# Mean layer pipeline: transposes split from the gather matmuls, steps of all engines re-staggered, shorter x load lead

A Trainium2 kernel in raw Bass, reviewed for correctness before it was run.

## The reference

~~~python
import numpy as np
import jax
import jax.numpy as jnp
def _softmax(x, axis=-1):
    return jax.nn.softmax(x, axis=axis)
def _gelu(x):
    return jax.nn.gelu(x, approximate=True)
def _silu(x):
    return jax.nn.silu(x)
def _sigmoid(x):
    return jax.nn.sigmoid(x)
def _layernorm(x, axis=-1, eps=1e-05):
    m = jnp.mean(x, axis=axis, keepdims=True)
    v = jnp.var(x, axis=axis, keepdims=True)
    return (x - m) / jnp.sqrt(v + eps)
def _scatter_add(tgt, idx, src, axis=0):
    return tgt.at[idx].add(src)
def _segment_sum(src, seg, n):
    return jax.ops.segment_sum(src, seg, n)
kernel_name = 'mk_gnn_resnorm_d4_gnn_r64_590b6a'
def setup_inputs(seed: int=0):
    np.random.seed(seed)
    _w = jnp.asarray
    def _rec_inputs():
        import jax
        import jax.numpy as jnp
        _gk = jax.random.key(seed)
        x = -0.0002117 + 1 * jax.random.normal(jax.random.fold_in(_gk, 1), (50000, 256), jnp.float32)
        src = jax.random.randint(jax.random.fold_in(_gk, 2), (25000,), 0, 50000, jnp.int32)
        dst = jax.random.randint(jax.random.fold_in(_gk, 3), (25000,), 0, 50000, jnp.int32)
        _o = jnp.argsort(dst, stable=True)
        src = src[_o]
        dst = dst[_o]
        edge_type_16 = jax.random.randint(jax.random.fold_in(_gk, 13), (25000,), 0, 16, jnp.int32)
        edge_type_24 = jax.random.randint(jax.random.fold_in(_gk, 14), (25000,), 0, 24, jnp.int32)
        edge_weight = jax.random.uniform(jax.random.fold_in(_gk, 15), (25000,), jnp.float32, 0.0, 1)
        return (x, src, dst, edge_type_16, edge_type_24, edge_weight)
    x, src, dst, edge_type_16, edge_type_24, edge_weight = _rec_inputs()
    def _L0_gnn_setup():
        import jax, jax.numpy as jnp
        import numpy as np
        N = 100000
        E = 50000
        F = 256
        O = 256
        EPS = 1e-05
        key = jax.random.key(seed)
        k0, k1, k2, k3, k4 = jax.random.split(key, 5)
        x = jax.random.normal(k0, (N, F), dtype=jnp.float32)
        edge_row = jax.random.randint(k1, (E,), 0, N, dtype=jnp.int32)
        edge_col = jax.random.randint(k2, (E,), 0, N, dtype=jnp.int32)
        edge_weight = jax.random.uniform(k3, (E,), dtype=jnp.float32)
        bound = float(np.sqrt(6.0 / (O + 2 * F)))
        W = jax.random.uniform(k4, (O, 2 * F), minval=-bound, maxval=bound, dtype=jnp.float32)
        gamma = jnp.ones((O,), dtype=jnp.float32)
        beta = jnp.zeros((O,), dtype=jnp.float32)
        return {'x': x, 'W': W, 'gamma': gamma, 'beta': beta, 'edge_weight': edge_weight, 'edge_row': edge_row, 'edge_col': edge_col}
    _L0_gnn_all = _L0_gnn_setup()
    _L0_gnn_in = {k: v for k, v in _L0_gnn_all.items() if k in ('W', 'gamma', 'beta')}
    del _L0_gnn_all
    def _L1_gnn_setup():
        import jax, jax.numpy as jnp
        import numpy as np
        NUM_BLOCKS = 64
        def rgcn_layer(x, src, dst, edge_type, W, root, bias):
            N, d = x.shape
            xj = x[src]
            out0 = x @ root + bias
            def body(out, inputs):
                r, Wr = inputs
                mask = (edge_type == r).astype(x.dtype)
                s = jax.ops.segment_sum(xj * mask[:, None], dst, num_segments=N)
                cnt = jax.ops.segment_sum(mask, dst, num_segments=N)
                h = s / jnp.maximum(cnt, 1.0)[:, None]
                hb = h.reshape(N, NUM_BLOCKS, d // NUM_BLOCKS)
                out = out + jnp.einsum('nbi,bio->nbo', hb, Wr).reshape(N, d)
                return (out, None)
            R = W.shape[0]
            out, _ = jax.lax.scan(body, out0, (jnp.arange(R), W))
            return out
        key = jax.random.key(seed)
        ks = jax.random.split(key, 9)
        N, d, R, E = (50000, 256, 16, 12500)
        db = d // NUM_BLOCKS
        return {'node_emb': jax.random.normal(ks[0], (N, d), jnp.float32), 'edge_index': jax.random.randint(ks[1], (2, E), 0, N), 'edge_type': jax.random.randint(ks[2], (E,), 0, R), 'W1': jax.random.normal(ks[3], (R, NUM_BLOCKS, db, db), jnp.float32) * 0.1, 'root1': jax.random.normal(ks[4], (d, d), jnp.float32) * 0.05, 'bias1': jnp.zeros((d,), jnp.float32), 'W2': jax.random.normal(ks[5], (R, NUM_BLOCKS, db, db), jnp.float32) * 0.1, 'root2': jax.random.normal(ks[6], (d, d), jnp.float32) * 0.05, 'bias2': jnp.zeros((d,), jnp.float32)}
    _L1_gnn_all = _L1_gnn_setup()
    _L1_gnn_in = {k: v for k, v in _L1_gnn_all.items() if k in ('W1', 'root1', 'bias1', 'W2', 'root2', 'bias2')}
    del _L1_gnn_all
    def _L2_gnn_setup():
        import jax, jax.numpy as jnp
        import numpy as np
        N_ENT, N_REL, C, E = (100000, 24, 256, 300000)
        key = jax.random.key(seed)
        k1, k2, k3, k4, k5, k6 = jax.random.split(key, 6)
        return {'entity_emb': jax.random.normal(k1, (N_ENT, C), dtype=jnp.float32) * 0.1, 'relation_emb': jax.random.normal(k2, (N_REL, C), dtype=jnp.float32) * 0.1, 'fc_w': jax.random.normal(k3, (C, 2 * C), dtype=jnp.float32) * 0.05, 'fc_b': jax.random.normal(k4, (C,), dtype=jnp.float32) * 0.01, 'edge_index': jax.random.randint(k5, (2, E), 0, N_ENT, dtype=jnp.int32), 'edge_type': jax.random.randint(k6, (E,), 0, N_REL, dtype=jnp.int32), 'n_hops': 2}
    _L2_gnn_all = _L2_gnn_setup()
    _L2_gnn_in = {k: v for k, v in _L2_gnn_all.items() if k in ('relation_emb', 'fc_w', 'fc_b')}
    del _L2_gnn_all
    def _L3_gnn_setup():
        import jax, jax.numpy as jnp
        import numpy as np
        N_NODES = 100000
        N_EDGES = 50000
        DIM = 256
        LEAKY_SLOPE = 0.2
        EPS = 1e-12
        key = jax.random.key(seed)
        ks = jax.random.split(key, 8)
        embeddings = jax.random.normal(ks[0], (N_NODES, DIM), dtype=jnp.float32)
        edge_src = jax.random.randint(ks[1], (N_EDGES,), 0, N_NODES, dtype=jnp.int32)
        edge_dst = jax.random.randint(ks[2], (N_EDGES,), 0, N_NODES, dtype=jnp.int32)
        edge_val = jax.random.uniform(ks[3], (N_EDGES,), dtype=jnp.float32) / 32.0
        scale = 1.0 / np.sqrt(DIM)
        W1 = jax.random.normal(ks[4], (DIM, DIM), dtype=jnp.float32) * scale
        b1 = jax.random.normal(ks[5], (DIM,), dtype=jnp.float32) * 0.01
        W2 = jax.random.normal(ks[6], (DIM, DIM), dtype=jnp.float32) * scale
        b2 = jax.random.normal(ks[7], (DIM,), dtype=jnp.float32) * 0.01
        return {'embeddings': embeddings, 'edge_src': edge_src, 'edge_dst': edge_dst, 'edge_val': edge_val, 'W1': W1, 'b1': b1, 'W2': W2, 'b2': b2}
    _L3_gnn_all = _L3_gnn_setup()
    _L3_gnn_in = {k: v for k, v in _L3_gnn_all.items() if k in ('W1', 'b1', 'W2', 'b2')}
    del _L3_gnn_all
    return {'x': x, 'src': src, 'dst': dst, 'edge_type_16': edge_type_16, 'edge_type_24': edge_type_24, 'edge_weight': edge_weight, 'L0_gnn_W': _L0_gnn_in['W'], 'L0_gnn_gamma': _L0_gnn_in['gamma'], 'L0_gnn_beta': _L0_gnn_in['beta'], 'L1_gnn_W1': _L1_gnn_in['W1'], 'L1_gnn_root1': _L1_gnn_in['root1'], 'L1_gnn_bias1': _L1_gnn_in['bias1'], 'L1_gnn_W2': _L1_gnn_in['W2'], 'L1_gnn_root2': _L1_gnn_in['root2'], 'L1_gnn_bias2': _L1_gnn_in['bias2'], 'L2_gnn_relation_emb': _L2_gnn_in['relation_emb'], 'L2_gnn_fc_w': _L2_gnn_in['fc_w'], 'L2_gnn_fc_b': _L2_gnn_in['fc_b'], 'L3_gnn_W1': _L3_gnn_in['W1'], 'L3_gnn_b1': _L3_gnn_in['b1'], 'L3_gnn_W2': _L3_gnn_in['W2'], 'L3_gnn_b2': _L3_gnn_in['b2']}
def reference(x, src, dst, edge_type_16, edge_type_24, edge_weight, L0_gnn_W, L0_gnn_gamma, L0_gnn_beta, L1_gnn_W1, L1_gnn_root1, L1_gnn_bias1, L1_gnn_W2, L1_gnn_root2, L1_gnn_bias2, L2_gnn_relation_emb, L2_gnn_fc_w, L2_gnn_fc_b, L3_gnn_W1, L3_gnn_b1, L3_gnn_W2, L3_gnn_b2):
    import jax
    import jax.numpy as jnp
    def _L0_gnn_ref(x, W, gamma, beta, edge_weight, edge_row, edge_col):
        import jax, jax.numpy as jnp
        import numpy as np
        N = 100000
        E = 50000
        F = 256
        O = 256
        EPS = 1e-05
        agg = jax.ops.segment_sum(edge_weight[:, None] * x[edge_col], edge_row, num_segments=x.shape[0])
        support = jnp.concatenate([agg, x], axis=1)
        out = support @ W.T
        mu = jnp.mean(out, axis=-1, keepdims=True)
        var = jnp.mean(jnp.square(out - mu), axis=-1, keepdims=True)
        out = (out - mu) * jax.lax.rsqrt(var + EPS) * gamma + beta
        return jax.nn.relu(out)
    def _L1_gnn_ref(node_emb, edge_index, edge_type, W1, root1, bias1, W2, root2, bias2):
        import jax, jax.numpy as jnp
        import numpy as np
        NUM_BLOCKS = 64
        def rgcn_layer(x, src, dst, edge_type, W, root, bias):
            N, d = x.shape
            xj = x[src]
            out0 = x @ root + bias
            def body(out, inputs):
                r, Wr = inputs
                mask = (edge_type == r).astype(x.dtype)
                s = jax.ops.segment_sum(xj * mask[:, None], dst, num_segments=N)
                cnt = jax.ops.segment_sum(mask, dst, num_segments=N)
                h = s / jnp.maximum(cnt, 1.0)[:, None]
                hb = h.reshape(N, NUM_BLOCKS, d // NUM_BLOCKS)
                out = out + jnp.einsum('nbi,bio->nbo', hb, Wr).reshape(N, d)
                return (out, None)
            R = W.shape[0]
            out, _ = jax.lax.scan(body, out0, (jnp.arange(R), W))
            return out
        src, dst = (edge_index[0], edge_index[1])
        x = jax.nn.relu(rgcn_layer(node_emb, src, dst, edge_type, W1, root1, bias1))
        x = rgcn_layer(x, src, dst, edge_type, W2, root2, bias2)
        return x
    def _L2_gnn_ref(entity_emb, relation_emb, fc_w, fc_b, edge_index, edge_type, n_hops):
        import jax, jax.numpy as jnp
        import numpy as np
        N_ENT, N_REL, C, E = (100000, 24, 256, 300000)
        N = entity_emb.shape[0]
        head, tail = (edge_index[0], edge_index[1])
        rel_e = relation_emb[edge_type]
        def agg(x):
            a_input = jnp.concatenate([x[head], x[tail]], axis=-1)
            e = jnp.sum((a_input @ fc_w.T + fc_b) * rel_e, axis=-1)
            e = jnp.where(e > 0, e, 0.2 * e)
            m = jax.ops.segment_max(e, head, num_segments=N)
            ex = jnp.exp(e - jax.lax.stop_gradient(m)[head])
            denom = jax.ops.segment_sum(ex, head, num_segments=N)
            w = ex / denom[head]
            agg_emb = jax.ops.segment_sum(x[tail] * w[:, None], head, num_segments=N)
            return agg_emb + x
        x = entity_emb
        res = entity_emb
        for _ in range(n_hops):
            x = agg(x)
            norm = jnp.maximum(jnp.linalg.norm(x, axis=-1, keepdims=True), 1e-12)
            x = x / norm
            res = res + x
        return x
    def _L3_gnn_ref(embeddings, edge_src, edge_dst, edge_val, W1, b1, W2, b2):
        import jax, jax.numpy as jnp
        import numpy as np
        N_NODES = 100000
        N_EDGES = 50000
        DIM = 256
        LEAKY_SLOPE = 0.2
        EPS = 1e-12
        ego_emb = embeddings @ W1.T + b1
        messages = edge_val[:, None] * embeddings[edge_src]
        neighbor_emb = jax.ops.segment_sum(messages, edge_dst, num_segments=embeddings.shape[0])
        interaction_emb = neighbor_emb * embeddings
        side_emb = (neighbor_emb + interaction_emb) @ W2.T + b2
        out = ego_emb + side_emb
        out = jnp.where(out >= 0, out, LEAKY_SLOPE * out)
        norm = jnp.sqrt(jnp.sum(out * out, axis=1, keepdims=True))
        return out / jnp.maximum(norm, EPS)
    edge_index = jnp.stack([src, dst])
    x = _layernorm(x + _L0_gnn_ref(x, L0_gnn_W, L0_gnn_gamma, L0_gnn_beta, edge_weight, src, dst), axis=-1)
    x = _layernorm(x + _L1_gnn_ref(x, edge_index, edge_type_16, L1_gnn_W1, L1_gnn_root1, L1_gnn_bias1, L1_gnn_W2, L1_gnn_root2, L1_gnn_bias2), axis=-1)
    x = _layernorm(x + _L2_gnn_ref(x, L2_gnn_relation_emb, L2_gnn_fc_w, L2_gnn_fc_b, edge_index, edge_type_24, 2), axis=-1)
    x = _layernorm(x + _L3_gnn_ref(x, src, dst, edge_weight, L3_gnn_W1, L3_gnn_b1, L3_gnn_W2, L3_gnn_b2), axis=-1)
    return x
_drawn_inputs = setup_inputs
def setup_inputs(seed=0):
    import zlib
    import numpy as np
    out = dict(_drawn_inputs(seed))
    spreads = {'L0_gnn_gamma': (1.0, 0.2),
     'L0_gnn_beta': (0.0, 0.1),
     'L1_gnn_bias1': (0.0, 0.1),
     'L1_gnn_bias2': (0.0, 0.1)}
    factors = {'L2_gnn_relation_emb': 200.0,
     'L2_gnn_fc_w': 200.0,
     'L2_gnn_fc_b': 200.0,
     'L3_gnn_b1': 64.0,
     'L3_gnn_b2': 64.0,
     'L3_gnn_W2': 2.97}
    for name, (base, spread) in spreads.items():
        noise = np.random.default_rng([zlib.crc32(name.encode()), seed]).standard_normal(out[name].shape)
        drawn = base * np.exp(spread * noise) if base else spread * noise
        out[name] = jnp.asarray(drawn.astype(out[name].dtype))
    for name, factor in factors.items():
        out[name] = (out[name] * factor).astype(out[name].dtype)
    return out
~~~

## The kernel before

This version passed the check below.

Parts that the change does not touch are left out, as marked.

~~~python
from contextlib import ExitStack
import numpy as np
import concourse.bass as bass
from concourse import mybir
F32 = mybir.dt.float32
BF16 = mybir.dt.bfloat16
F16 = mybir.dt.float16
I32 = mybir.dt.int32
ALU = mybir.AluOpType
ACT = mybir.ActivationFunctionType
AX = mybir.AxisListType
P = 128
N_NODES, D, N_EDGES = 50000, 256, 25000
TILES = -(-N_NODES // P)
ROWS = TILES * P
RING = 8
ALL_ROWS = ROWS + RING * P
PAIRS = RING // 2
EP, EC = 125, 200
MAX_ITEMS = TILES + N_EDGES // P
ITEM_CHUNKS = -(-(MAX_ITEMS + 3 * RING) // P)
ITEMS = ITEM_CHUNKS * P
R1, R2 = 16, 24
GROUP = 32
K3 = 3 * GROUP
EPS = 1e-5
FAR = 1 << 20
assert EP * EC == N_EDGES and max(R1, R2) < GROUP
OTHER, NODE, KIND, WEIGHT = range(4)
LOAD, STORE, LAST = range(3)
# ... lines 31 to 42 left out
class Phase:
# ... lines 44 to 48 left out
    def sem(self, name):
        s = self.ctx.enter_context(self.nc.semaphore(f"{self.name}_{name}"))
        self.sems.append(s)
        return s
    def pool_dma_sem(self, name):
        return self.nc.alloc_semaphore(f"{self.name}_{name}")
    def sb(self, name, shape, dt):
        return self.ctx.enter_context(self.nc.sbuf_tensor(f"{self.name}_{name}", shape, dt))
    def ps(self, name, shape, dt=F32):
        return self.ctx.enter_context(self.nc.psum_tensor(f"{self.name}_ps_{name}", shape, dt))
# ... lines 59 to 66 left out
def load_groups(eng, graph):
    return eng.value_load(graph.groups[0:1, 0:1], min_val=1, max_val=-(-MAX_ITEMS // RING))
def move_tiles(sp, graph, s, tiles, source, result, target, residual=None, lead=0):
    load_regs, store_regs = ([sp.alloc_register(f"{s['name']}_{n}{k}") for k in range(RING)] for n in ("load", "store"))
    def rows_of(regs, field, first_item):
# ... lines 72 to 82 left out
    for slot in range(RING):
        sp.dma_start(target[ROWS + slot * P:ROWS + (slot + 1) * P, :], result[:, slot, :]).then_inc(s["stored"][slot], 16)
    rows = rows_of(load_regs, LOAD, 0)
    for k in range(RING):
# ... lines 87 to 91 left out
    with sp.Fori(0, groups) as g:
        rows, next_rows = rows_of(store_regs, STORE, g * RING), rows_of(load_regs, LOAD, (g + 1) * RING + lead)
        for k in range(RING):
# ... lines 95 to 97 left out
            sp.wait_ge(s["out_ready"], item + 1)
            sp.dma_start(target[bass.ds(rows[k], P), :], result[:, k, :]).then_inc(s["stored"][k], 16)
            if not lead:
                load(next_rows[k], k, item + 1)
    for slot in range(RING):
        sp.wait_ge(s["stored"][slot], (groups + 1) * 16)
        sp.sem_inc(s["passed"], 1)
        for sem in (s["in_x"][slot],) if residual is None else (s["in_x"][slot], s["in_res"][slot]):
            sp.wait_ge(sem, (groups + 1 + (slot < lead)) * 16)
            sp.sem_inc(s["passed"], 1)
def gather_rows(pool, graph, s, index, gathered, source, extra=0):
# ... lines 109 to 138 left out
    for slot in range(RING):
        pool.wait_ge(s["in_g"][slot], (groups + 1 + (slot < extra)) * 16)
        pool.sem_inc(s["passed"], 1)
def ring_sems(ph, x_done, g_done="g_done", residual=False):
    s = {k: ph.sem(k) for k in ("zeroed", "out_ready", "passed", "g_zeroed", "index_copied")}
    s["in_x"] = [ph.sem(f"in_x{k}") for k in range(RING)]
# ... lines 145 to 207 left out
def sort_edges(nc, c, arrays, graphs, item_records):
    src, dst, kind16, kind24, weight = arrays
    HALF = RING // 2
# ... lines 211 to 375 left out
def make_items(nc, c, graphs, item_records, item_rows):
    with Phase(nc, "items") as ph:
# ... lines 378 to 387 left out
        KEEP = 3
        with nc.Block() as block:
# ... lines 390 to 419 left out
            def _(sp):
                for o in range(2):
                    sp.dma_start(graphs[o].meta[:], item_records[o].rearrange("(p i) f -> p i f", p=P)).then_inc(s_in, 16)
                sp.wait_ge(s_tab, 1)
                with nc.allow_non_contiguous_dma(reason="small tables turned once"):
                    for o in range(2):
                        rows_i, rows_f = item_rows[o]
# ... lines 427 to 442 left out
class Pair:
    def __init__(self, group, n):
# ... lines 445 to 448 left out
        self.both = slice(self.slot, self.slot + 2)
    def each(self):
        return [(self.item + q, self.slot + q) for q in range(2)]
    def wait(self, eng, sem):
        eng.wait_ge(sem, self.number + 1)
    def wait_items(self, eng, sem):
        eng.wait_ge(sem, self.item + 2)
def run_pairs(eng, graph, steps):
    groups = load_groups(eng, graph)
    for n in range(-max(ahead for _, ahead in steps), 0):
# ... lines 459 to 462 left out
        for n in range(PAIRS):
            for step, ahead in steps:
                step(Pair(g, n + ahead))
class Norm:
    def __init__(self, ph, name, eps):
        self.sum, self.minus_mean, self.squares, self.sd, self.scale, self.bias = (
            ph.sb(f"{name}_{k}", [P, RING], F32) for k in ("sum", "minus_mean", "squares", "sd", "scale", "bias"))
        self.junk = ph.sb(f"{name}_junk", [P, 2, D], F32)
        self.centred, self.squared, self.rooted, self.scaled, self.shifted = (
            ph.sem(f"{name}_{k}") for k in ("centred", "squared", "rooted", "scaled", "shifted"))
        self.eps = eps
    def centre(self, dve, pair):
        dve.tensor_scalar(self.minus_mean[:, pair.both], self.sum[:, pair.both], -1.0 / D, None, ALU.mult)\
            .then_inc(self.centred, 1)
    def spread(self, act, pair, values):
        pair.wait(act, self.centred)
        for _, k in pair.each():
            act.activation(self.junk[:, k % 2, :], values[:, k, :], ACT.Square, bias=self.minus_mean[:, k:k + 1],
                           accum_out=self.squares[:, k:k + 1]).then_inc(self.squared, 1)
        pair.wait_items(act, self.squared)
        act.activation(self.sd[:, pair.both], self.squares[:, pair.both], ACT.Sqrt, scale=1.0 / D, bias=self.eps[:])\
            .then_inc(self.rooted, 1)
    def invert(self, dve, pair):
        pair.wait(dve, self.rooted)
        dve.reciprocal(self.scale[:, pair.both], self.sd[:, pair.both]).then_inc(self.scaled, 1)
    def shift(self, dve, pair):
        pair.wait(dve, self.scaled)
        dve.tensor_tensor(self.bias[:, pair.both], self.minus_mean[:, pair.both], self.scale[:, pair.both], ALU.mult)\
            .then_inc(self.shifted, 1)
    def apply(self, act, s, pair, result, values):
        pass_wait(act, s, self.shifted, pair.number + 1)
        for _, k in pair.each():
            act.wait_ge(s["stored"][k], (pair.lap + 1) * 16)
            act.activation(result[:, k, :], values[:, k, :], ACT.Identity, scale=self.scale[:, k:k + 1],
                           bias=self.bias[:, k:k + 1]).then_inc(s["out_ready"], 1)
def mean_layer(nc, c, graph, w, gamma, beta, eps, x_in, x_out):
    with Phase(nc, "l0") as ph:
        x, gathered, agg_t, x_t, products, scaled, shifted, summed, result = (
            ph.sb(k, [P, RING, D], F32) for k in ("x", "gathered", "agg_t", "x_t", "products", "scaled", "shifted",
                                                  "summed", "result"))
        index = ph.sb("index", [P, RING, 1], I32)
        hot = ph.sb("hot", [P, RING, P], F32)
        ps_a = [ph.ps(f"a{k}", [P, 2 * D])[:, 0:D] for k in range(2)]
        ps_x = [ph.ps(f"x{k}", [P, 2 * D])[:, 0:D] for k in range(2)]
        ps_b = [ph.ps(f"b{k}", [P, 2 * D])[:, 0:D] for k in range(4)]
        s = ring_sems(ph, "summed")
        for k in ("g_done", "made", "a_done", "acc", "xt", "b_done", "products", "scaled", "shifted", "summed"):
            s[k] = ph.sem(k)
        inner, outer = Norm(ph, "inner", eps), Norm(ph, "outer", eps)
        with nc.Block() as block:
            @block.sync
            def _(sp):
                move_tiles(sp, graph, s, x, x_in, result, x_out, lead=4)
            @block.gpsimd
            def _(pool):
                gather_rows(pool, graph, s, index, gathered, x_in, extra=2)
            @block.vector
            def _(dve):
                def make(pair):
                    for j, k in pair.each():
                        one_hot(dve, c, graph, hot[:, k, :], j, graph.meta[:, bass.ds(j, 1), WEIGHT], s["made"])
                def accumulate(pair):
                    for j, k in pair.each():
                        pass_wait(dve, s, s["a_done"], j + 1)
                        dve.wait_ge(s["acc"], j + 1)
                        dve.scalar_tensor_tensor(agg_t[:, k, :], agg_t[:, (k - 1) % RING, :],
                                                 graph.keep[:, bass.ds(j, 1)], ps_a[k % 2], ALU.mult, ALU.add)\
                            .then_inc(s["acc"], 1)
                        one_hot(dve, c, graph, hot[:, (k + 2) % RING, :], j + 2, graph.meta[:, bass.ds(j + 2, 1), WEIGHT],
                                s["made"])
                def centre_inner(pair):
                    pair.wait_items(dve, s["products"])
                    inner.centre(dve, pair)
                def combine(pair):
                    for j, k in pair.each():
                        dve.scalar_tensor_tensor(scaled[:, k, :], products[:, k, :], inner.minus_mean[:, k:k + 1],
                                                 gamma[:], ALU.add, ALU.mult).then_inc(s["scaled"], 1)
                    pair.wait(dve, inner.scaled)
                    for j, k in pair.each():
                        dve.wait_ge(s["scaled"], j + 1)
                        dve.scalar_tensor_tensor(shifted[:, k, :], scaled[:, k, :], inner.scale[:, k:k + 1], beta[:],
                                                 ALU.mult, ALU.add).then_inc(s["shifted"], 1)
                    for j, k in pair.each():
                        dve.wait_ge(s["shifted"], j + 1)
                        dve.scalar_tensor_tensor(summed[:, k, :], shifted[:, k, :], 0.0, x[:, k, :], ALU.max, ALU.add,
                                                 accum_out=outer.sum[:, k:k + 1]).then_inc(s["summed"], 1)
                def centre_outer(pair):
                    pair.wait_items(dve, s["summed"])
                    outer.centre(dve, pair)
                dve.memset(agg_t[:], 0.0).then_inc(s["zeroed"], 1)
                dve.memset(result[:], 0.0).then_inc(s["zeroed"], 1)
                dve.wait_ge(s["zeroed"], 2)
                dve.sem_inc(s["acc"], 1)
                make(Pair(0, 0))
                run_pairs(dve, graph, ((lambda p: outer.invert(dve, p), 0), (centre_outer, 1),
                                       (lambda p: inner.invert(dve, p), 2), (lambda p: outer.shift(dve, p), 0),
                                       (centre_inner, 3), (accumulate, 5), (combine, 2)))
            @block.scalar
            def _(act):
                def evacuate(pair):
                    for j, k in pair.each():
                        act.wait_ge(s["a_done"], j + 1)
                        act.copy(x_t[:, k, :], ps_x[k % 2]).then_inc(s["xt"], 1)
                def take(pair):
                    for j, k in pair.each():
                        act.wait_ge(s["b_done"], j + 1)
                        act.activation(products[:, k, :], ps_b[k % 4], ACT.Identity, accum_out=inner.sum[:, k:k + 1])\
                            .then_inc(s["products"], 1)
                run_pairs(act, graph, ((lambda p: outer.spread(act, p, summed), 1),
                                       (lambda p: inner.spread(act, p, products), 3),
                                       (lambda p: outer.apply(act, s, p, result, summed), 0), (take, 4), (evacuate, 5)))
            @block.tensor
            def _(pe):
                def gather_sum(pair):
                    for j, k in pair.each():
                        pe.wait_ge(s["in_g"][k], (pair.lap + 1) * 16)
                        pe.wait_ge(s["made"], j + 1)
                        for f in range(2):
                            last = pe.matmul(ps_a[k % 2][:, f * P:(f + 1) * P], gathered[:, k, f * P:(f + 1) * P],
                                             hot[:, k, :], start=True, stop=True)
                        last.then_inc(s["g_done"], 1)
                        pe.wait_ge(s["in_x"][k], (pair.lap + 1) * 16)
                        for f in range(2):
                            last = pe.transpose(ps_x[k % 2][:, f * P:(f + 1) * P], x[:, k, f * P:(f + 1) * P], c.ident[:])
                        last.then_inc(s["a_done"], 1)
                def product(pair):
                    for j, k in pair.each():
                        pe.wait_ge(s["acc"], j + 2)
                        pe.wait_ge(s["xt"], j + 1)
                        for i in range(4):
                            left = agg_t if i < 2 else x_t
                            last = pe.matmul(ps_b[k % 4], left[:, k, i % 2 * P:(i % 2 + 1) * P], w[:, i, :],
                                             start=(i == 0), stop=(i == 3))
                        last.then_inc(s["b_done"], 1)
                run_pairs(pe, graph, ((product, 4), (gather_sum, 5)))
class OldNorm:
    def __init__(self, ph, s, name):
        self.stats = ph.sb(f"{name}_stats", [P, 2, 6], F32)
        self.mv = ph.sb(f"{name}_mv", [P, 2, 2], F32)
        self.sd = ph.sb(f"{name}_sd", [P, 2], F32)
        self.rs = ph.sb(f"{name}_rs", [P, 2], F32)
        self.st, self.ag, self.dev, self.inv = (ph.sem(f"{name}_{k}") for k in ("st", "ag", "dev", "inv"))
    def moments(self, dve, s, values, j, p):
        dve.bn_stats(self.stats[:, p, :], values).then_inc(self.st, 1)
        pass_wait(dve, s, self.st, j + 1)
        dve.bn_aggr(self.mv[:, p, :], self.stats[:, p, :]).then_inc(self.ag, 1)
    def deviation(self, act, eps, j, p):
        act.wait_ge(self.ag, j + 1)
        act.activation(self.sd[:, p:p + 1], self.mv[:, p, 1:2], ACT.Sqrt, bias=eps[:]).then_inc(self.dev, 1)
    def inverse(self, dve, j, p):
        dve.wait_ge(self.dev, j + 1)
        dve.reciprocal(self.rs[:, p:p + 1], self.sd[:, p:p + 1]).then_inc(self.inv, 1)
    def apply(self, dve, out, values, p):
        return dve.tensor_scalar(out, values, self.mv[:, p, 0:1], self.rs[:, p:p + 1], ALU.subtract, ALU.mult)
def count_edges(nc, c, graph, node_rows):
    HALF = RING // 2
    with Phase(nc, "count") as ph:
        hot = ph.sb("hot", [P, RING, P], BF16)
        kind = ph.sb("kind", [P, RING, R1], BF16)
        window = ph.sb("window", [P, R1, ITEMS], F32)
        total = ph.sb("total", [P, R1, ITEMS], F32)
        names = ph.sb("names", [P, ITEM_CHUNKS, P], F16)
        row = ph.sb("row", [P, 2, RING, P], F16)
        hot_t = ph.sb("hot_t", [P, 2, RING, P], F32)
        kind2 = ph.sb("kind2", [P, 2, RING, R1], F32)
        own = ph.sb("own", [P, 2, RING, R1], F32)
        ps_c = [ph.ps(f"c{h}", [P, 2 * D])[:, 0:HALF * R1] for h in range(2)]
        ps_n = ph.ps("n", [P, 2 * D])[:, 0:P]
        ps_e = [ph.ps(f"e{h}", [P, 2 * D])[:, 0:RING * R1] for h in range(2)]
        s = {k: ph.sem(k) for k in ("made", "counted", "taken", "zeroed", "passed", "turned", "named", "named_out",
                                    "summed", "hot_t", "kind2", "looked", "own", "shared", "chain", "last")}
        row_in = [ph.sem(f"row{h}") for h in range(2)]
        with nc.Block() as block:
            @block.sync
            def _(sp):
                sp.wait_ge(s["named"], ITEM_CHUNKS)
                sp.dma_start(node_rows.rearrange("(q p) n -> p q n", p=P), names[:]).then_inc(s["named_out"], 16)
                sp.wait_ge(s["named_out"], 16)
                groups = load_groups(sp, graph)
                for h in range(2):
# ... lines 643 to 654 left out
            def _(dve):
# ... lines 656 to 658 left out
                def make(item, half):
                    for q in range(HALF):
                        dve.tensor_scalar(hot[:, half * HALF + q, :], c.iota16[:, 0:P],
                                          graph.meta[:, bass.ds(item + q, 1), NODE], None, ALU.is_equal)
                    kinds(kind[:, half * HALF:(half + 1) * HALF, :], item, HALF).then_inc(s["made"], 1)
                dve.memset(window[:], 0.0).then_inc(s["zeroed"], 1)
                dve.memset(graph.share[:], 1.0).then_inc(s["chain"], 1)
# ... lines 666 to 675 left out
                for r in range(R1):
                    last = dve.tensor_tensor_scan(total[:, r, :], graph.keep[:], window[:, r, :], 0.0, ALU.mult, ALU.add)
                last.then_inc(s["summed"], 1)
                def look(j, g, h, lap):
                    dve.wait_ge(row_in[h], (lap + 1) * 16)
                    dve.sem_inc(s["passed"], 1)
                    dve.tensor_scalar(hot_t[:, h], row[:, h], c.item_id[:, 0:1], None, ALU.is_equal).then_inc(s["hot_t"], 1)
                    kinds(kind2[:, h], j, RING).then_inc(s["kind2"], 1)
                def take(j, g, h):
                    dve.wait_ge(s["looked"], g + 1)
                    dve.tensor_tensor(own[:, h], kind2[:, h], ps_e[h].rearrange("p (k r) -> p k r", r=R1), ALU.mult)\
# ... lines 687 to 691 left out
                with dve.Fori(0, (groups + 1) // 2) as pair:
                    for h in range(2):
                        g = pair * 2 + h
                        look((g + 1) * RING, g + 1, 1 - h, pair + h)
                        take(g * RING, g, h)
                        dve.wait_ge(s["kind2"], g + 2)
                dve.drain().then_inc(s["last"], 1)
# ... lines 699 to 703 left out
            def _(act):
                for q in range(ITEM_CHUNKS):
                    act.wait_ge(s["turned"], q + 1)
                    act.copy(names[:, q, :], ps_n).then_inc(s["named"], 1)
                groups = load_groups(act, graph)
# ... lines 709 to 716 left out
            def _(pe):
                for q in range(ITEM_CHUNKS):
                    if q:
                        pe.wait_ge(s["named"], q)
                    pe.transpose(ps_n, graph.meta[:, q * P:(q + 1) * P, NODE], c.ident[:]).then_inc(s["turned"], 1)
                groups = load_groups(pe, graph)
                with pe.Fori(0, groups) as g:
                    for half in range(2):
                        pe.wait_ge(s["made"], g * 2 + half + 1)
                        pe.wait_ge(s["taken"], g * 2 + half + 1)
                        for q in range(HALF):
# ... lines 728 to 731 left out
                regs = [pe.alloc_register(f"last{k}") for k in range(RING)]
                pe.wait_ge(s["summed"], 1)
                with pe.Fori(0, (groups + 1) // 2) as pair:
                    for h in range(2):
# ... lines 736 to 742 left out
                        last.then_inc(s["looked"], 1)
def relation_layer(nc, c, graph, name, root, table, bias, eps, x_in, x_out, residual=None):
    with Phase(nc, name) as ph:
        x = ph.sb("x", [P, RING, D], F32)
# ... lines 747 to 757 left out
        biased = ph.sb("biased", [P, 4, D], F32)
        summed = ph.sb("summed", [P, 2, D], F32)
        result = ph.sb("result", [P, RING, D], F32)
        ps_x = [ph.ps(f"x{k}", [P, 2 * D])[:, 0:D] for k in range(2)]
        ps_k = ph.ps("k", [P, 4 * D], BF16)
        ps_w = ph.ps("w", [P, 4 * D])
        ps_b = [ph.ps(f"b{k}", [P, 2 * D])[:, 0:D] for k in range(2)]
        s = ring_sems(ph, "a_done", "multiplied", residual is not None)
        for k in ("made_kind", "made_hot", "a_done", "xt", "kt", "w_done", "multiplied", "message", "b_done", "total",
                  "biased"):
            s[k] = ph.sem(k)
        norm = OldNorm(ph, s, "norm") if residual is not None else None
        with nc.Block() as block:
            @block.sync
            def _(sp):
                move_tiles(sp, graph, s, x, x_in, result, x_out, None if residual is None else (res, residual))
            @block.gpsimd
            def _(pool):
                gather_rows(pool, graph, s, index, gathered, x_in)
            @block.vector
            def _(dve):
# ... lines 779 to 794 left out
                def finish(j, k, lap):
                    p = k % 2
                    dve.wait_ge(s["b_done"], j + 1)
                    dve.scalar_tensor_tensor(total[:, p, :], total[:, 1 - p, :], graph.keep[:, bass.ds(j, 1)],
                                             ps_b[p], ALU.mult, ALU.add).then_inc(s["total"], 1)
# ... lines 800 to 802 left out
                    if residual is not None:
                        dve.wait_ge(s["in_res"][k], (lap + 1) * 16)
                        dve.wait_ge(s["biased"], j + 1)
                        dve.tensor_tensor(summed[:, p, :], biased[:, k % 4, :], res[:, k, :], ALU.add)\
                            .then_inc(s["res_done"], 1)
                        dve.wait_ge(s["res_done"], j + 1)
                        norm.moments(dve, s, summed[:, p, :], j, p)
                def normalise(j, k, lap):
                    norm.inverse(dve, j, k % 2)
                    dve.wait_ge(s["stored"][k], (lap + 1) * 16)
                    dve.wait_ge(norm.inv, j + 1)
                    norm.apply(dve, result[:, k, :], summed[:, k % 2, :], k % 2).then_inc(s["out_ready"], 1)
                dve.memset(total[:], 0.0).then_inc(s["zeroed"], 1)
                dve.memset(result[:], 0.0).then_inc(s["zeroed"], 1)
                dve.wait_ge(s["zeroed"], 2)
                groups = load_groups(dve, graph)
# ... lines 819 to 833 left out
            def _(act):
                def evacuate(j, k, lap):
                    act.wait_ge(s["a_done"], j + 1)
                    act.copy(kind_t[:, k % 2, :], ps_k[0:K3, 0:P]).then_inc(s["kt"], 1)
                    act.activation(x_t[:, k % 2, :], ps_x[k % 2], ACT.Copy, scale=first[:, k:k + 1])\
                        .then_inc(s["xt"], 1)
                groups = load_groups(act, graph)
                evacuate(*at(0, 0))
                evacuate(*at(0, 1))
                evacuate(*at(0, 2))
                if residual is not None:
                    norm.deviation(act, eps, 0, 0)
                with act.Fori(0, groups) as g:
                    for k in range(RING):
                        j = g * RING + k
                        evacuate(*at(g, k + 3))
                        if residual is not None:
                            norm.deviation(act, eps, j + 1, (k + 1) % 2)
                        else:
                            act.wait_ge(s["stored"][k], (g + 1) * 16)
                            act.wait_ge(s["biased"], j + 1)
                            act.activation(result[:, k, :], biased[:, k % 4, :], ACT.Relu).then_inc(s["out_ready"], 1)
            @block.tensor
            def _(pe):
                def turn(j, k, lap):
                    pe.wait_ge(s["made_kind"], j + 1)
                    pe.transpose(ps_k[0:K3, 0:P], kind[:, k, :], c.ident_b[:])
                    pe.wait_ge(s["in_x"][k], (lap + 1) * 16)
                    for f in range(2):
                        last = pe.transpose(ps_x[k % 2][:, f * P:(f + 1) * P], x[:, k, f * P:(f + 1) * P], c.ident[:])
                    last.then_inc(s["a_done"], 1)
                def blocks(j, k, lap):
                    pe.wait_ge(s["kt"], j + 1)
# ... lines 867 to 871 left out
                    last.then_inc(s["w_done"], 1)
                def products(j, k, lap):
                    pe.wait_ge(s["made_hot"], j + 1)
                    pe.wait_ge(s["xt"], j + 1)
                    for f in range(2):
                        pe.matmul(ps_b[k % 2], x_t[:, k % 2, f * P:(f + 1) * P], root[:, f, :], start=(f == 0), stop=False)
                    pe.wait_ge(s["message"], j + 1)
                    for i in range(2):
                        last = pe.matmul(ps_b[k % 2], hot[:, k % 2, :], message[:, k % 2, i, :], start=False, stop=(i == 1))
                    last.then_inc(s["b_done"], 1)
                groups = load_groups(pe, graph)
                turn(*at(0, 0))
                blocks(*at(0, 0))
                turn(*at(0, 1))
# ... lines 886 to 893 left out
def at_plus(j, k, lap, more):
    return j + more, (k + more) % RING, lap + (k + more) // RING
def interaction_layer(nc, c, graph, w1, w2, bias, eps, x_in, x_out):
    with Phase(nc, "l3") as ph:
        x = ph.sb("x", [P, RING, D], F32)
# ... lines 899 to 918 left out
        with nc.Block() as block:
# ... lines 920 to 926 left out
            def _(dve):
                def make(j, k, lap):
                    one_hot(dve, c, graph, hot[:, k % 2, :], j, graph.meta[:, bass.ds(j, 1), WEIGHT], s["made"])
                def accumulate(j, k, lap):
                    p = k % 2
                    dve.wait_ge(s["a_done"], j + 1)
                    dve.scalar_tensor_tensor(agg_t[:, p, :], agg_t[:, 1 - p, :], graph.keep[:, bass.ds(j, 1)], ps_a[p],
                                             ALU.mult, ALU.add).then_inc(s["acc"], 1)
                    make(*at_plus(j, k, lap, 2))
                    dve.wait_ge(s["xt"], j + 1)
                    dve.wait_ge(s["acc"], j + 1)
                    dve.scalar_tensor_tensor(mix_t[:, p, :], x_t[:, p, :], 1.0, agg_t[:, p, :], ALU.add, ALU.mult)\
                        .then_inc(s["mix"], 1)
                def activate(j, k, lap):
                    p = k % 2
                    dve.wait_ge(s["b_done"], j + 1)
                    dve.tensor_tensor(biased[:, p, :], ps_b[p], bias[:], ALU.add).then_inc(s["biased"], 1)
                    dve.wait_ge(s["biased"], j + 1)
                    dve.scalar_tensor_tensor(leaky[:, p, :], biased[:, p, :], 0.2, biased[:, p, :], ALU.mult, ALU.max)\
                        .then_inc(s["leaky"], 1)
                def add(j, k, lap):
# ... lines 948 to 954 left out
                    dve.scalar_tensor_tensor(summed[:, p, :], leaky[:, p, :], length[:, 2, p:p + 1], x[:, k, :],
                                             ALU.mult, ALU.add).then_inc(s["summed"], 1)
                    dve.wait_ge(s["summed"], j + 1)
                    norm.moments(dve, s, summed[:, p, :], j, p)
                def normalise(j, k, lap):
                    norm.inverse(dve, j, k % 2)
                    dve.wait_ge(s["stored"][k], (lap + 1) * 16)
                    dve.wait_ge(norm.inv, j + 1)
                    norm.apply(dve, result[:, k, :], summed[:, k % 2, :], k % 2).then_inc(s["out_ready"], 1)
                dve.memset(agg_t[:], 0.0).then_inc(s["zeroed"], 1)
                dve.memset(result[:], 0.0).then_inc(s["zeroed"], 1)
                dve.wait_ge(s["zeroed"], 2)
                groups = load_groups(dve, graph)
# ... lines 968 to 982 left out
            def _(act):
                def evacuate(j, k, lap):
                    act.wait_ge(s["a_done"], j + 1)
                    act.copy(x_t[:, k % 2, :], ps_x[k % 2]).then_inc(s["xt"], 1)
                def measure(j, k, lap):
                    p = k % 2
# ... lines 989 to 1006 left out
            def _(pe):
                def gather_sum(j, k, lap):
                    pe.wait_ge(s["in_g"][k], (lap + 1) * 16)
                    pe.wait_ge(s["made"], j + 1)
                    for f in range(2):
                        last = pe.matmul(ps_a[k % 2][:, f * P:(f + 1) * P], gathered[:, k, f * P:(f + 1) * P],
                                         hot[:, k % 2, :], start=True, stop=True)
                    last.then_inc(s["g_done"], 1)
                    pe.wait_ge(s["in_x"][k], (lap + 1) * 16)
                    for f in range(2):
                        last = pe.transpose(ps_x[k % 2][:, f * P:(f + 1) * P], x[:, k, f * P:(f + 1) * P], c.ident[:])
                    last.then_inc(s["a_done"], 1)
                def product(j, k, lap):
                    pe.wait_ge(s["acc"], j + 1)
                    pe.wait_ge(s["xt"], j + 1)
                    for i in range(2):
                        pe.matmul(ps_b[k % 2], x_t[:, k % 2, i * P:(i + 1) * P], w1[:, i, :], start=(i == 0), stop=False)
                    pe.wait_ge(s["mix"], j + 1)
                    for i in range(2):
                        last = pe.matmul(ps_b[k % 2], mix_t[:, k % 2, i * P:(i + 1) * P], w2[:, i, :], start=False,
                                         stop=(i == 1))
                    last.then_inc(s["b_done"], 1)
                groups = load_groups(pe, graph)
                gather_sum(*at(0, 0))
# ... lines 1031 to 1038 left out
MASK = -1e30
FLOOR = -1e29
TINY = 1e-24
LN_SCALE = 16
class InverseRoot:
    def __init__(self, ph, name):
# ... lines 1045 to 1050 left out
        self.have_v, self.logged, self.first, self.s_a, self.s_b, self.done = (
            ph.sem(f"{name}_{k}") for k in ("have_v", "logged", "first", "s_a", "s_b", "done"))
    def guess(self, act, shift, j, p):
        act.wait_ge(self.have_v, j + 1)
        act.activation(self.log[:, p:p + 1], self.v[:, p:p + 1], ACT.Ln, scale=float(2 ** LN_SCALE)).then_inc(self.logged, 1)
# ... lines 1056 to 1058 left out
    def refine(self, dve, j, p):
# ... lines 1060 to 1065 left out
        dve.tensor_tensor(self.root[:, q], self.b[:, q], y, ALU.mult).then_inc(self.done, 1)
def attention_hop(nc, c, graph, name, head_w, tail_w, shift, x_in, x_out, residual=None):
    last_hop = residual is not None
    with Phase(nc, name) as ph:
# ... lines 1070 to 1113 left out
        with nc.Block() as block:
# ... lines 1115 to 1121 left out
            def _(dve):
                def make(j, k, lap):
                    dve.tensor_scalar(kind[:, k, :], c.iota[:, 0:GROUP], graph.meta[:, bass.ds(j, 1), KIND], None,
                                      ALU.is_equal)
                    dve.tensor_scalar(mask[:, k, :], c.iota[:, 0:P], graph.meta[:, bass.ds(j, 1), NODE], MASK,
                                      ALU.not_equal, ALU.mult).then_inc(s["made"], 1)
                def score(j, k, lap):
                    p = k % 2
# ... lines 1130 to 1135 left out
                def maximum(j, k, lap):
# ... lines 1137 to 1150 left out
                    dve.scalar_tensor_tensor(minus_max[:, q], small[:, 1, q], -1.0, old, ALU.mult, ALU.min)\
                        .then_inc(s["mm"], 1)
                def combine(j, k, lap):
                    p = k % 2
                    q = slice(p, p + 1)
# ... lines 1156 to 1206 left out
                dve.tensor_scalar(restart[:], graph.keep[:], FLOOR, -FLOOR, ALU.mult, ALU.add).then_inc(s["zeroed"], 1)
                dve.memset(result[:], 0.0).then_inc(s["zeroed"], 1)
                dve.wait_ge(s["zeroed"], 2)
                groups = load_groups(dve, graph)
# ... lines 1211 to 1227 left out
            def _(act):
# ... lines 1229 to 1231 left out
                def heads(j, k, lap):
                    act.wait_ge(s["hw_done"], j + 1)
                    act.copy(head_t[0:R2, k % 2, :], ps_h[0:R2, 0:P]).then_inc(s["ht"], 1)
                def evacuate(j, k, lap):
                    act.wait_ge(s["turned"], j + 1)
                    act.copy(x_t[:, k % 2, :], ps_x[:, 0:D]).then_inc(s["xt"], 1)
                    act.copy(kind_t[:, k % 2, :], ps_k[0:GROUP, 0:P]).then_inc(s["kt"], 1)
                def exponentials(j, k, lap):
# ... lines 1240 to 1244 left out
                def measure(j, k, lap):
# ... lines 1246 to 1248 left out
                    inv.guess(act, shift, j, k % 2)
                def outer(j, k, lap):
                    inv2.guess(act, shift, j, k % 2)
                steps = [(leak, 4), (heads, 5), (evacuate, 6), (exponentials, 4), (measure, 2)]
# ... lines 1253 to 1265 left out
            def _(pe):
                def turn(j, k, lap):
                    pe.wait_ge(s["made"], j + 1)
                    pe.transpose(ps_k[0:GROUP, 0:P], kind[:, k, :], c.ident[:])
                    pe.wait_ge(s["in_x"][k], (lap + 1) * 16)
                    for f in range(2):
                        last = pe.transpose(ps_x[:, f * P:(f + 1) * P], x[:, k, f * P:(f + 1) * P], c.ident[:])
                    last.then_inc(s["turned"], 1)
                def project(j, k, lap):
                    p = k % 2
                    pe.wait_ge(s["kt"], j + 1)
                    pe.wait_ge(s["in_g"][k], (lap + 1) * 16)
                    pe.matmul(ps_w[:, 0:D + 1], kind_t[0:R2, p, :], tail_w[0:R2, :], start=True, stop=True)
                    pe.wait_ge(s["xt"], j + 1)
                    for f in range(2):
                        last = pe.matmul(ps_h[0:R2, 0:P], head_w[:, f, 0:R2], x_t[:, p, f * P:(f + 1) * P],
# ... lines 1282 to 1395 left out
def build(nc, a, out):
    def dram(name, shape, dt=F32):
        return nc.dram_tensor(name, shape, dt).ap()
    with ExitStack() as ctx:
        def sb(name, shape, dt):
            return ctx.enter_context(nc.sbuf_tensor(name, shape, dt))
# ... lines 1402 to 1408 left out
        with ExitStack() as prep:
            def sb_prep(name, shape, dt):
                return prep.enter_context(nc.sbuf_tensor(name, shape, dt))
# ... lines 1412 to 1435 left out
def kernel(**inputs):
# ... lines 1437 to 1440 left out
    aps = {k[3:]: nc.dram_tensor(k, v.shape, mybir.dt.from_np(v.dtype), kind="ExternalInput").ap()
           for k, v in arrays.items()}
    out = nc.dram_tensor("out", (ALL_ROWS, D), F32, kind="ExternalOutput").ap()
# ... lines 1444 to 1447 left out
~~~

## The change

The change shortens the software pipeline of `mean_layer`. The PE step that both summed gathered rows and transposed `x` becomes two steps, `gather_sum` (signalling `a_done`) and `turn` (signalling `turned`), so each can run at its own distance ahead. Evacuation, product, the inner norm and `outer.spread` move one pair closer to the output, and the order within a trip lets ACT and DVE feed each other sooner. `a_done` now also frees gather slots, and the `x` load lead falls from 4 items to 2 to match `combine` at one pair ahead.

~~~diff
--- before.py
+++ after.py
@@ -504,16 +504,16 @@
         hot = ph.sb("hot", [P, RING, P], F32)
         ps_a = [ph.ps(f"a{k}", [P, 2 * D])[:, 0:D] for k in range(2)]
         ps_x = [ph.ps(f"x{k}", [P, 2 * D])[:, 0:D] for k in range(2)]
         ps_b = [ph.ps(f"b{k}", [P, 2 * D])[:, 0:D] for k in range(4)]
-        s = ring_sems(ph, "summed")
-        for k in ("g_done", "made", "a_done", "acc", "xt", "b_done", "products", "scaled", "shifted", "summed"):
+        s = ring_sems(ph, "summed", "a_done")
+        for k in ("turned", "made", "a_done", "acc", "xt", "b_done", "products", "scaled", "shifted", "summed"):
             s[k] = ph.sem(k)
         inner, outer = Norm(ph, "inner", eps), Norm(ph, "outer", eps)
         with nc.Block() as block:
             @block.sync
             def _(sp):
-                move_tiles(sp, graph, s, x, x_in, result, x_out, lead=4)
+                move_tiles(sp, graph, s, x, x_in, result, x_out, lead=2)
             @block.gpsimd
             def _(pool):
                 gather_rows(pool, graph, s, index, gathered, x_in, extra=2)
             @block.vector
@@ -553,25 +553,25 @@
                 dve.memset(result[:], 0.0).then_inc(s["zeroed"], 1)
                 dve.wait_ge(s["zeroed"], 2)
                 dve.sem_inc(s["acc"], 1)
                 make(Pair(0, 0))
-                run_pairs(dve, graph, ((lambda p: outer.invert(dve, p), 0), (centre_outer, 1),
-                                       (lambda p: inner.invert(dve, p), 2), (lambda p: outer.shift(dve, p), 0),
-                                       (centre_inner, 3), (accumulate, 5), (combine, 2)))
+                run_pairs(dve, graph, ((lambda p: inner.invert(dve, p), 1), (centre_inner, 2), (combine, 1),
+                                       (lambda p: outer.invert(dve, p), 0), (lambda p: outer.shift(dve, p), 0),
+                                       (accumulate, 5), (centre_outer, 1)))
             @block.scalar
             def _(act):
                 def evacuate(pair):
                     for j, k in pair.each():
-                        act.wait_ge(s["a_done"], j + 1)
+                        act.wait_ge(s["turned"], j + 1)
                         act.copy(x_t[:, k, :], ps_x[k % 2]).then_inc(s["xt"], 1)
                 def take(pair):
                     for j, k in pair.each():
                         act.wait_ge(s["b_done"], j + 1)
                         act.activation(products[:, k, :], ps_b[k % 4], ACT.Identity, accum_out=inner.sum[:, k:k + 1])\
                             .then_inc(s["products"], 1)
-                run_pairs(act, graph, ((lambda p: outer.spread(act, p, summed), 1),
-                                       (lambda p: inner.spread(act, p, products), 3),
-                                       (lambda p: outer.apply(act, s, p, result, summed), 0), (take, 4), (evacuate, 5)))
+                run_pairs(act, graph, ((lambda p: outer.spread(act, p, summed), 0),
+                                       (lambda p: inner.spread(act, p, products), 2), (evacuate, 4), (take, 3),
+                                       (lambda p: outer.apply(act, s, p, result, summed), 0)))
             @block.tensor
             def _(pe):
                 def gather_sum(pair):
                     for j, k in pair.each():
@@ -579,13 +579,15 @@
                         pe.wait_ge(s["made"], j + 1)
                         for f in range(2):
                             last = pe.matmul(ps_a[k % 2][:, f * P:(f + 1) * P], gathered[:, k, f * P:(f + 1) * P],
                                              hot[:, k, :], start=True, stop=True)
-                        last.then_inc(s["g_done"], 1)
+                        last.then_inc(s["a_done"], 1)
+                def turn(pair):
+                    for j, k in pair.each():
                         pe.wait_ge(s["in_x"][k], (pair.lap + 1) * 16)
                         for f in range(2):
                             last = pe.transpose(ps_x[k % 2][:, f * P:(f + 1) * P], x[:, k, f * P:(f + 1) * P], c.ident[:])
-                        last.then_inc(s["a_done"], 1)
+                        last.then_inc(s["turned"], 1)
                 def product(pair):
                     for j, k in pair.each():
                         pe.wait_ge(s["acc"], j + 2)
                         pe.wait_ge(s["xt"], j + 1)
@@ -593,9 +595,9 @@
                             left = agg_t if i < 2 else x_t
                             last = pe.matmul(ps_b[k % 4], left[:, k, i % 2 * P:(i % 2 + 1) * P], w[:, i, :],
                                              start=(i == 0), stop=(i == 3))
                         last.then_inc(s["b_done"], 1)
-                run_pairs(pe, graph, ((product, 4), (gather_sum, 5)))
+                run_pairs(pe, graph, ((turn, 4), (product, 3), (gather_sum, 5)))
 class OldNorm:
     def __init__(self, ph, s, name):
         self.stats = ph.sb(f"{name}_stats", [P, 2, 6], F32)
         self.mv = ph.sb(f"{name}_mv", [P, 2, 2], F32)
~~~

## The check

The check is the build for the chip, then a run in the instruction-level simulator with its race detector on. The run must end, and the outputs must be finite and agree with the reference within bounds. The ways it can end:

A. it passes
B. a data race: two accesses to the same memory (SBUF, PSUM or DRAM) that nothing orders, a PSUM bank conflict among them
C. a semaphore race: a wait that different increments can meet, or an increment or clear that is not ordered with a wait and can change what the wait sees
D. deadlock or hang: instructions wait on each other for ever, whether the build finds the cycle, the simulator stops, or the run times out
E. NaN or inf turns up in an output or on the way
F. wrong values: finite, but they differ from the reference by more than the check allows
G. a read of memory that was never written or still holds another tile's data, or an access out of bounds
H. the build refuses the kernel: no space, an operand or instruction that the hardware rules do not allow, or a check of the builder such as low-precision accumulation
I. the chip stops the program with an error

## The review, before the run

Notation: in trip b an engine handles pair b+ahead. A pair is two items, and rings hold four pairs.

**ps_x (least trusted).** There are two banks, indexed `k % 2`, so each pair uses both. PE writes them in `turn` and ACT reads them in `evacuate`. The read after write is ordered by `turned`. For the reverse direction, `turn(b+4)` must follow `evacuate(b+3)`.

- Before the change, PE ran `(product, 4), (gather_sum, 5)`. The `pe.wait_ge(s["xt"], j + 1)` in product(b+4) stood ahead of the transposes of pair b+5, so the banks had been copied out.
- Now PE runs `((turn, 4), (product, 3), (gather_sum, 5))`. The wait on `xt` for pair b+3 is in product(b+3), which comes after turn(b+4). Earlier PE trips waited only for `xt` of pair b+2.

Other paths that might order it:
- `made` for pair b+4 comes from accumulate(b+3), in DVE trip b-2. That knows nothing of ACT trip b-1, where evacuate(b+3) sits.
- `in_x` for first item t = 2(b+4): with lead 2, SP apparently issues this load at step 2b-2, before that step's `out_ready` wait. It has seen `out_ready` through item 2b-3 (ACT trip b-2) and `summed` for item 2b. That `summed` depends on ACT only up to take(b+1), also in trip b-2.
- The second item is covered in steady state, because its load follows `out_ready` of item 2b-2, which ACT issues after evacuate(b+3).

The prologue is barer. PE does turn(0), gather_sum(1), turn(1). All of `x` for pairs 0 to 3 comes from the initial loads, and `made` for items 2 and 3 comes from accumulate(0), which involves no ACT work. The transpose of item 2 may write `ps_x[0]` while ACT still has to copy item 0. The first `xt` wait is in product(0), after turn(1). Nothing orders that write with the read. The Trainium skill's "PSUM — Partial Sum Buffer" says hardware does not arbitrate a PE write against an ACT read of one bank and quadrant. Real timing may usually leave a gap, but no semaphore guarantees it.

**Closed suspicions.**
- ps_a: gather_sum(b+5) overwrites what accumulate(b+4) reads. `made` for item j is raised by the one-hot issued on DVE after accumulate of item j-2, so it is ordered.
- ps_b: four banks. product(b+3) waits for `xt` of b+3, which ACT issues after take(b+1).
- x_t, agg_t, hot: four pairs deep. `turned` or `a_done` of the new pair (for `hot`, `a_done` of the pair before it) follows the old pair's PE reads.
- products: take(b+3) follows outer.spread(b), which waits for centre_outer(b). That is later on DVE than combine(b-1).
- summed: combine(b+1) follows inner.invert(b+1), whose `rooted` wait is past apply(b-3).
- minus_mean, scale, bias: each same-engine read is ordered by the `rooted`/`centred` round trip or by `scaled`.
- x: reload waits for `summed`, which follows the transpose through `xt`, `b_done` and `products`.

**Counts.** Let G be the number of groups.
- The last load needs `summed` 8G+2, and combine ahead 1 supplies exactly 8G+2.
- turn reaches item 8G+7, and loads reach 8G+9.
- gather_sum still reaches 8G+9, matching `extra=2`.
- `acc` starts at 1, so `j + 2` is right.
- `a_done` rises once per item and serves DVE and the gather queue. No visible line in this layer still uses the removed `g_done`.

**Deadlock.** ACT trip b needs DVE steps that depend on ACT trip b-1 or on ACT step 1 of trip b. PE turn(b+4) needs SP work from pair b-1. The prologue's extra loads need combine(0), which uses only the first eight items. There is no cycle.

**Shapes, space, numerics.** Shapes and arithmetic are unchanged. PSUM stays at 2+2+4 banks, and one semaphore replaces another.

Chances: A 8%, B 84%, C 3%, D 2%, E 0.5%, F 1.5%, G 0.5%, H 0.3%, I 0.2%.

Forecast: B.

## The result

The version failed with a data race.

~~~text
PsumBankConflict: PSUM bank conflict (core 0): PE WRITE(l0_ps_x0) and the earlier Activation READ(l0_ps_x0) both use PSUM bank 2, partitions 0-31, and nothing orders them: the earlier instruction is Activation instruction #154 and engine PE is only synchronized with Activation instructions through #153. Two engines may not access one 2048-byte PSUM bank within the same 32-partition quadrant at the same time, reads included and whether or not their bytes overlap (here partitions 0-127 on Activation and 0-127 on PE): the bank is one single-ported RAM per partition and the hardware does not arbitrate. On trn2 the NEFF runs to completion and NRT reports TRAINIUM_NC_ERROR_TYPE_PSUM_COLLISION (NRT_EXEC_COMPLETED_WITH_ERR, code 1004), a colliding read can return corrupted data and a colliding Activation or DVE write is mostly dropped; measured for every pairing of a PE write, an Activation read or write and a DVE read or write in one block, clean across quadrants and across banks. Order the two with a semaphore wait, or put them on different banks. (neuron-cc's scheduler fences such pairs, in a pass concourse does not run; Tile serializes the accesses to each PSUM bank.)
Prior Instruction I-2958 : ACT TensorCopy wait:S[l0_turned]>=1 out=[dt.float32@l0_x_t_set:[[2048, 128], [1, 256]]] in=[dt.float32@l0_ps_x0_set:[[512, 128], [1, 256]]]  update:S[l0_xt]++1
Current Instruction I-3178 :  PE Matmult wait:S[l0_in_x2]>=16 out=[dt.float32@l0_ps_x0_set:[[512, 128], [1, 128]]] in=[dt.float32@ident_set:[[128, 128], [1, 128]], dt.float32@l0_x_set+512:[[2048, 128], [1, 128]]] start_tensor_calc=True stop_tensor_calc=True is_transpose=True tile_size=(128, 128) tile_position=(0, 0) 
~~~

## The repair

A later version passed the same check. Against the failing version:

~~~diff
--- before.py
+++ after.py
@@ -590,19 +590,19 @@
                 def product(pair):
                     for j, k in pair.each():
                         pe.wait_ge(s["acc"], j + 2)
                         pe.wait_ge(s["xt"], j + 1)
                         for i in range(4):
                             left = agg_t if i < 2 else x_t
                             last = pe.matmul(ps_b[k % 4], left[:, k, i % 2 * P:(i % 2 + 1) * P], w[:, i, :],
                                              start=(i == 0), stop=(i == 3))
                         last.then_inc(s["b_done"], 1)
-                run_pairs(pe, graph, ((turn, 4), (product, 3), (gather_sum, 5)))
+                run_pairs(pe, graph, ((product, 3), (turn, 4), (gather_sum, 5)))
 class OldNorm:
     def __init__(self, ph, s, name):
         self.stats = ph.sb(f"{name}_stats", [P, 2, 6], F32)
         self.mv = ph.sb(f"{name}_mv", [P, 2, 2], F32)
         self.sd = ph.sb(f"{name}_sd", [P, 2], F32)
         self.rs = ph.sb(f"{name}_rs", [P, 2], F32)
         self.st, self.ag, self.dev, self.inv = (ph.sem(f"{name}_{k}") for k in ("st", "ag", "dev", "inv"))
     def moments(self, dve, s, values, j, p):
         dve.bn_stats(self.stats[:, p, :], values).then_inc(self.st, 1)
~~~

## Why

The fault is the step order in `run_pairs(pe, graph, ((turn, 4), (product, 3), (gather_sum, 5)))`. It puts the transposes of the next pair ahead of the wait on `xt` that shows the previous pair has been copied out of `ps_x`.

There are two `ps_x` banks, chosen by `k % 2`, and a pair holds two items, so every pair uses both. PE writes them in `turn`. ACT reads them in `evacuate`, which waits for `turned` and raises `xt`. `turned` orders the read after the write. The other direction, the next write after the read, needs PE to have waited on `xt` or on something raised after that copy. The only PE line of this layer that waits on `xt` is `pe.wait_ge(s["xt"], j + 1)` in `product`.

The largest distance ahead on PE is 5, so the lead-in starts at n = -5. The body of that loop is left out; taking a step to have work once n plus its distance reaches 0, which fits the message:

- n = -5: gather_sum of pair 0.
- n = -4: turn of pair 0 (items 0 and 1), then gather_sum of pair 1.
- n = -3: turn of pair 1 (items 2 and 3), then product of pair 0.

The first wait on `xt` is in product of pair 0, after the transposes of items 2 and 3. What PE waits for before the first of those does not involve the copy. `in_x` of slot 2 comes from an initial load, and `made` for items 2 and 3 is raised by DVE in `accumulate(0)`.

The message names this pair of instructions. The earlier one is the ACT copy with `wait:S[l0_turned]>=1`, which is evacuate of item 0 out of `l0_ps_x0`. The later one is the PE transpose with `wait:S[l0_in_x2]>=16`, reading `l0_x_set+512`. That offset is slot 2 times 256, so it is the first half of item 2, and it writes `l0_ps_x0`. PE is synchronized through ACT instruction #153, and the copy is #154.

Before the change the order was `((product, 4), (gather_sum, 5))` with the transposes inside `gather_sum`. There too the transposes ran one pair ahead of `product`, but `product` stood first in the trip. The new `turn` keeps the distance of one pair and loses the order.

The repair is that one line: `((product, 3), (turn, 4), (gather_sum, 5))`. At n = -3, product of pair 0 now waits for `xt` to reach 1 and then 2 before PE comes to the transposes of items 2 and 3. In trip b, product(b+3) waits for both copies of pair b+3 before turn(b+4) writes the same two banks. This supplies the missing order, so it is a cure and not a silenced check.

It adds no cycle: product(b+3) needs evacuate(b+3), which needs turn(b+3), one PE trip earlier. The rest of the change is kept unaltered in the later version that passed: the split of `a_done` and `turned`, `lead=2`, and the new orders on ACT and DVE. None of it is the cause.

The evidence does not settle how many later pairs also lacked an order, because the tool reports one conflict. By the visible lines the first item of each later pair is not ordered either, but part of `move_tiles` is left out. Nor does the report say whether the two accesses met in time, only that nothing orders them.

## On a chip

Yes, it could do harm: the Trainium skill's PSUM page says the hardware does not arbitrate a TensorE write against a ScalarE access to the same bank and quadrant, and that a collision raises an error status and can corrupt the read. Even without a same-cycle meeting, an early transpose could overwrite an item that ACT has not yet copied, since no semaphore forbids it. Whether the two would actually meet in time on a chip is not run.

## The review in hindsight

The review was right in letter and place. The deciding step was to ask what orders the next write of `ps_x` after ACT's read. It found that the wait on `xt` for pair b+3 sits in product(b+3), which "comes after turn(b+4)".

It then checked the other possible paths, `made` and `in_x`, before calling the place open. Last it counted out the lead-in: "The transpose of item 2 may write `ps_x[0]` while ACT still has to copy item 0." Those are the two instructions in the message.

The comparison with the old order, where the `xt` wait in `product` stood ahead of the transposes, showed what the change had lost. The steady-state remarks about loads lean on parts of `move_tiles` that are left out, and the review marked that with "apparently"; the forecast did not need them.

## What to carry to other kernels

When a pipeline step is split or the steps of one engine are put in a new order, check which buffers were protected only because a wait in one step stood ahead of a write in another. For each PSUM bank that is used again, name the wait on the writing engine that shows the last reader is done, and see that it comes before the write in that engine's code order. Count out the lead-in trips as well, because initial loads and early increments can satisfy waits there without the reader having run.
